# Masked multi-head attention followed by graph-attention layers with feed-forward blocks

A Trainium2 kernel in raw Bass, and a series of changes to it. Each change is traced through the code, then its result is given.

The first part computes multi-head attention graph by graph, in groups of four graphs, with graph number i = GROUP * t + j. TensorE makes transposes, projections, scores and output products in PSUM, ScalarE takes the exponentials and copies, VectorE does masking, normalisation and the residual, and GpSimd builds masks and applies the layer norms. Each compute engine walks the groups in pairs through `steps`, with double-buffered qk, v, probs and x tiles, while the next group's projections are slotted between the current graphs' products. Explicit counting semaphores order the engines; some of them begin at START so that the first wait on a buffer is already met. The second part runs L layers of graph attention with a GELU feed-forward block and layer norms in the same style.

## The inputs

The reference program's inputs, by name, type and shape:

~~~text
x: float32 [64, 128, 256]
adj: int32 [64, 128, 128]
L0_gnn_Wq: float32 [256, 256]
L0_gnn_Wk: float32 [256, 256]
L0_gnn_Wv: float32 [256, 256]
L0_gnn_Wo: float32 [256, 256]
L1_gnn_attn_w: float32 [3, 512]
L1_gnn_attn_b: float32 [3]
L1_gnn_W1: float32 [3, 256, 1024]
L1_gnn_b1: float32 [3, 1024]
L1_gnn_W2: float32 [3, 1024, 256]
L1_gnn_b2: float32 [3, 256]
L1_gnn_g1: float32 [3, 256]
L1_gnn_beta1: float32 [3, 256]
L1_gnn_g2: float32 [3, 256]
L1_gnn_beta2: float32 [3, 256]
~~~

## The kernel

This version passes the check below. Parts that the changes do not touch are left out, as marked.

~~~python
from contextlib import ExitStack
import concourse.bass as bass
from concourse import mybir
F32 = mybir.dt.float32
F32R = mybir.dt.float32r
I32 = mybir.dt.int32
ALU = mybir.AluOpType
ACT = mybir.ActivationFunctionType
P = 128
GROUP = 4
EPS = 1e-5
MASKED = -1e30
FFB = [0, 1, 2, 0, 1, 2, 0, 1]
START = 1
LOWEST = -3.0e38
def split_product(pe, out, w, x, w_of, x_of, ks=(0, 1)):
    terms = [(a, b, k) for k in ks for a, b in ((0, 0), (0, 1), (1, 0))]
    for n, (a, b, k) in enumerate(terms):
        last = pe.matmul(out, w_of(w[a], k), x_of(x[b], k), start=(n == 0 and k == 0),
                         stop=(n == len(terms) - 1 and k == 1))
    return last
def gnn_kernel(nc, x_in, adj, Wq, Wk, Wv, Wo, attn_w, attn_b, W1, b1, W2, b2, g1, beta1, g2, beta2, out):
    B, N, D = x_in.shape
    L, F = b1.shape
    NH = 8
    DK = D // NH
    KT = D // P
    FT = F // P
    NG = B // GROUP
    TOK = GROUP * N
    T = L * NG
    SCALE = 1.0 / float(DK) ** 0.5
    assert N == P and KT == 2 and TOK == 512 and FT == 8 and NG % 2 == 0
    hist = nc.dram_tensor("hist", [T + NG, GROUP, N, D], F32).ap()
    mask_hist = nc.dram_tensor("mask_hist", [NG, GROUP, N, N], F32).ap()
# ... lines 36 to 42 left out
    def block_of(dram, t):
        return dram[bass.ds(t, 1)].rearrange("o j p d -> p (o j) d")
    with ExitStack() as whole:
        def tensor_maker(ctx, stage=""):
            return lambda name, shape, dt=F32: ctx.enter_context(nc.sbuf_tensor(stage + name, shape, dt))
        def sem_maker(ctx):
            return lambda *names: [ctx.enter_context(nc.semaphore(n)) for n in names]
        sb, sems = tensor_maker(whole), sem_maker(whole)
        ps = whole.enter_context(nc.psum_tensor("ps", [P, 8, 512], F32))
# ... lines 52 to 65 left out
        XW = D + 2
# ... lines 67 to 76 left out
        def load_w1(e, layer):
            e.dma_start(w1_raw[:], W1[bass.ds(layer, 1)].rearrange("o (k p) f -> p (o k) f", p=P)).then_inc(w_ld, 16)
        def load_w2(e, layer):
            e.dma_start(w2_raw[:], W2[bass.ds(layer, 1)].rearrange("o (m p) d -> p (o m) d", p=P)).then_inc(w_ld, 16)
# ... lines 81 to 91 left out
        def hold_dve(e, sem, value):
            e.wait_ge(sem, value)
            n = holds["dve"] = holds["dve"] + 1
            e.memset(fence_dve[:, n:n + 1], 0.0)
        def hold_pool(e, sem, value):
            e.wait_ge(sem, value)
            n = holds["pool"] = holds["pool"] + 1
            e.tensor_tensor(fence_pool[:, n:n + 1], half_neg[:, 0:1], half_neg[:, 0:1], ALU.add)
        def layernorm_on_pool(e, chain, n0, stats, inv, y, dest, done=None):
            e.tensor_tensor(inv[:, 0, :], stats[:, :, 1], eps[:], ALU.add).then_inc(chain, 1)
            e.tensor_scalar(inv[:, 1, :], stats[:, :, 0], -1.0, None, ALU.mult).then_inc(chain, 1)
            e.wait_ge(chain, n0 + 1)
            e.tensor_tensor(inv[:, 2, :], inv[:, 0, :], half_neg[:], ALU.pow).then_inc(chain, 1)
            e.wait_ge(chain, n0 + 3)
            e.tensor_tensor(inv[:, 3, :], inv[:, 1, :], inv[:, 2, :], ALU.mult).then_inc(chain, 1)
            hold_pool(e, chain, n0 + 4)
            for j in range(GROUP):
                last = e.tensor_scalar(dest[:, j, :], y[:, j, 0:D], inv[:, 2, j:j + 1], inv[:, 3, j:j + 1],
                                       ALU.mult, ALU.add)
            last.then_inc(chain if done is None else done, 1)
        def ln_group(e, t, par):
            e.wait_ge(mv_out, t + 1)
            layernorm_on_pool(e, ln_chain, 4 * t, mv[par], inv, y[par], xo[par], ln_out)
            e.wait_ge(ln_out, START + t + 1)
        with ExitStack() as ctx:
# ... lines 117 to 126 left out
            mask1 = [sb(f"mask1_{i}", [P, GROUP, N]) for i in range(2)]
            xT = [sb("xT_hi", [P, KT, TOK], F32R), sb("xT_lo", [P, KT, TOK], F32R)]
            qk = [sb(f"qk{i}", [P, 4, TOK]) for i in range(2)]
            v = [sb(f"v{i}", [P, GROUP, D]) for i in range(2)]
            probs = [sb(f"probs{i}", [P, NH, N]) for i in range(2)]
            probsT = sb("probsT", [P, NH, N])
            peak = [sb(f"peak{i}", [P, NH]) for i in range(2)]
            neg_peak = [sb(f"neg_peak{i}", [P, NH]) for i in range(2)]
            den = [sb(f"den{i}", [P, NH]) for i in range(2)]
            rden = sb("rden", [P, NH])
            rden_cols = sb("rden_cols", [P, NH, DK])
            rdenT = sb("rdenT", [P, KT, N])
            att = sb("att", [P, KT, N])
            attT = [sb("attT_hi", [P, KT, N], F32R), sb("attT_lo", [P, KT, N], F32R)]
            stats = sb("a_stats", [P, GROUP, 6])
            wa_ld = sems("wqk_ld", "wvo_ld")
            wa_split, xq_ld = sems("wa_split", "xq_ld")
            x_ld = sems("x_ld_even", "x_ld_odd")
            (masks_made, xT_made, xT_hi_out, xT_lo_out, proj_made, proj_out, s_made, scored, peaked, exped,
             pT_made, pT_out_b, pT_out_a, pv_made, den_inv, rden_out, rdenT_made, rdenT_out, att_out,
             attT_hi_out, attT_lo_out, wo_made, y_out, bn_out, eye_made, eye_added) = sems(
                "masks_made", "xT_made", "xT_hi_out", "xT_lo_out", "proj_made", "proj_out", "s_made", "scored",
                "peaked", "exped", "pT_made", "pT_out_b", "pT_out_a", "pv_made", "den_inv", "rden_out",
                "rdenT_made", "rdenT_out", "att_out", "attT_hi_out", "attT_lo_out", "wo_made", "y_out", "bn_out",
                "eye_made", "eye_added")
            S = ps[:, 0:4, 0:2 * N]
            WO = ps[:, 0, 0:D]
            A = [ps[:, 4, :], ps[:, 5, :]]
            PB = [ps[:, 6, :], ps[:, 7, :]]
            def steps(e, body, first=0):
                with e.Fori(first, NG // 2 - 1) as q:
                    for par in range(2):
                        body(q, par, True, True)
                body(NG // 2 - 1, 0, True, False)
                body(NG // 2 - 1, 1, False, False)
            def graphs(q, par, a1):
                t = 2 * q + par
                for j in range(GROUP):
                    if j + 2 < GROUP:
                        yield j, GROUP * t + j, True, (True, t, par, j + 2)
                    else:
                        yield j, GROUP * t + j, a1 or j + 1 < GROUP, (a1, t + 1, 1 - par, j + 2 - GROUP)
            block = ctx.enter_context(nc.Block())
            @block.sync
            def _(e):
                def load(t, par):
                    e.dma_start(xl[par][:], block_of(x_g, t)).then_inc(x_ld[par], 16)
                    e.dma_start(adjl[par][:], block_of(adj_g, t)).then_inc(x_ld[par], 16)
                for sem in stored + mask1_st:
                    e.sem_inc(sem, START)
                e.dma_start(xq[:], block_of(x_g, 0)).then_inc(xq_ld, 16)
                for n, w in ((0, Wq), (1, Wk)):
                    e.dma_start(w_raw[:, n], w.rearrange("(k p) n -> p k n", p=P)).then_inc(wa_ld[0], 16)
                load(0, 0)
                load(1, 1)
                e.wait_ge(xT_made, 2)
                e.dma_start(xq[:], block_of(x_g, 1)).then_inc(xq_ld, 16)
                load_w1(e, 0)
                load_w2(e, 0)
                def body(q, par, more):
                    t = 2 * q + par
                    if more:
                        e.wait_ge(xT_made, 2 * (t + 2))
                        e.dma_start(xq[:], block_of(x_g, t + 2)).then_inc(xq_ld, 16)
                    e.wait_ge(masks_made, 2 * (t + 1))
                    e.dma_start(block_of(mask_hist, t), mask1[par][:]).then_inc(mask1_st[par], 16)
                    if more:
                        e.wait_ge(y_out, START + GROUP * (t + 1))
                        load(t + 2, par)
                    if not isinstance(t, int) or t < NG - 1:
                        e.wait_ge(ln_out, START + t + 1)
                        e.dma_start(block_of(hist, t), xo[par][:]).then_inc(stored[par], 16)
                with e.Fori(0, NG // 2 - 1) as q:
                    for par in range(2):
                        body(q, par, True)
                for t in range(2):
                    e.wait_ge(mask1_st[t], START + 16)
                    load_step(e, t, t, 0)
                body(NG // 2 - 1, 0, False)
                body(NG // 2 - 1, 1, False)
                for par in range(2):
                    e.wait_ge(mask1_st[par], START + 16 * (NG // 2))
            @block.gpsimd
            def _(e):
                e.memset(ident[:], 0.0).then_inc(eye_made, 1)
                e.wait_ge(eye_made, 1)
                e.affine_select(out=ident[:], in_=ident[:], compare_op=ALU.not_equal, fill=1.0, base=0,
                                pattern=[[-1, P]], channel_multiplier=1).then_inc(ident_set, 1)
                e.memset(eps[:], EPS)
                e.memset(half_neg[:], -0.5).then_inc(eye_made, 1)
                e.sem_inc(ln_out, START)
                e.wait_ge(eye_made, 2)
                e.wait_ge(ident_set, 1)
                def make_masks(q1, par, t1):
                    hold_pool(e, x_ld[par], 32 * (q1 + 1))
                    e.tensor_scalar(mask[par][:], adjl[par][:], 0.0, MASKED, ALU.is_equal, ALU.mult).then_inc(masks_made, 1)
                    e.tensor_scalar(adj_f[:], adjl[par][:], 1.0, None, ALU.mult).then_inc(eye_added, 1)
                    e.wait_ge(eye_added, 2 * t1 + 1)
                    for j in range(GROUP):
                        ins = e.tensor_tensor(eye_sum[:, j, :], adj_f[:, j, :], ident[:], ALU.add)
                    ins.then_inc(eye_added, 1)
                    hold_pool(e, eye_added, 2 * t1 + 2)
                    hold_pool(e, mask1_st[par], START + 16 * q1)
                    e.tensor_scalar(mask1[par][:], eye_sum[:], 0.0, MASKED, ALU.is_le, ALU.mult).then_inc(masks_made, 1)
                make_masks(0, 0, 0)
                e.wait_ge(const_ld, 16 * (5 + 3 * L))
                e.tensor_tensor(affine[:, :, 2, :], affine[:, :, 1, :], b2_rows[:], ALU.add).then_inc(aff_set, 1)
                def body(q, par, a1, a2):
                    t = 2 * q + par
                    if a1:
                        e.wait_ge(masks_made, 2 * (t + 1))
                        e.wait_ge(peaked, GROUP * t + 1)
                        make_masks(q + (par + 1) // 2, 1 - par, t + 1)
                    if isinstance(t, int) and t == NG - 1:
                        return
                    e.wait_ge(stored[par], START + 16 * q)
                    ln_group(e, t, par)
                steps(e, body)
            @block.tensor
            def _(e):
                e.wait_ge(ident_set, 1)
                def transpose_x(t1, k):
                    if k == 0:
                        e.wait_ge(xq_ld, 16 * (t1 + 1))
                    if not isinstance(t1, int) or t1:
                        e.wait_ge(proj_out, 6 * t1 - 1 + k)
                    for j in range(GROUP):
                        mm = e.transpose(A[k][:, j * N:(j + 1) * N], xq[:, j, k * P:(k + 1) * P], ident[:])
                    mm.then_inc(xT_made, 1)
                def project(t1, par, n, parts=(0, 1)):
                    bank = A[n % 2]
                    if n == 0 and 0 in parts:
                        e.wait_ge(xT_hi_out, 2 * (t1 + 1))
                        e.wait_ge(xT_lo_out, 2 * (t1 + 1))
                    if n >= 2 and 0 in parts:
                        e.wait_ge(proj_out, 6 * t1 + n - 1)
                    if n < 4:
                        mm = split_product(e, bank, (w_hi, w_lo), xT,
# ... lines 265 to 272 left out
                    if 1 in parts:
                        mm.then_inc(proj_made, 1)
                def scores(i, par, j):
                    for h in range(NH):
                        r, c = h % 4, h // 4
                        rows = slice(DK * r, DK * (r + 1))
                        mm = e.matmul(S[:, r, c * N:(c + 1) * N], qk[par][rows, 2 * c, j * N:(j + 1) * N],
                                      qk[par][rows, 2 * c + 1, j * N:(j + 1) * N], start=True, stop=True)
                    mm.then_inc(s_made, 1)
                def fill(t, par, j, half, a1, a2, parts=(0, 1)):
                    if j < 3 and a1:
                        project(t + 1, 1 - par, 2 * j + half, parts)
                    if j == 3 and half == 0 and a2:
                        for k in parts:
                            transpose_x(t + 2, k)
                def output_product(i, has2):
                    if has2:
                        e.wait_ge(scored, i + 3)
                    e.wait_ge(y_out, START + i)
                    e.wait_ge(attT_hi_out, i + 1)
                    e.wait_ge(attT_lo_out, i + 1)
                    split_product(e, WO, attT, (w_hi, w_lo), lambda x, k: x[:, k, :],
                                  lambda w, k: w[:, 3, k, :]).then_inc(wo_made, 1)
                def body(q, par, a1, a2, before=True):
                    t = 2 * q + par
                    for j, i, has1, (has2, t2, par2, j2) in graphs(q, par, a1):
                        e.wait_ge(exped, 2 * i + 1)
                        e.wait_ge(rdenT_out, START + i)
                        for h in range(4, 8):
                            mm = e.transpose(PB[1][:, (h - 4) * N:(h - 3) * N], probs[j % 2][:, h, :], ident[:])
                        mm.then_inc(pT_made, 1)
                        fill(t, par, j, 0, a1, a2, parts=(0,))
                        e.wait_ge(exped, 2 * i + 2)
                        e.wait_ge(att_out, START + i)
                        for h in range(4):
                            mm = e.transpose(PB[0][:, h * N:(h + 1) * N], probs[j % 2][:, h, :], ident[:])
                        mm.then_inc(pT_made, 1)
                        fill(t, par, j, 0, a1, a2, parts=(1,))
                        if j or before:
                            output_product(i - 1, has1)
                        e.wait_ge(pT_out_b, i + 1)
                        e.wait_ge(rden_out, i + 1)
                        for k in range(KT):
                            mm = e.transpose(PB[1][:, k * N:(k + 1) * N],
                                             rden_cols[:, 4 * k:4 * k + 4].rearrange("p h d -> p (h d)"), ident[:])
                        mm.then_inc(rdenT_made, 1)
                        e.wait_ge(pT_out_a, i + 1)
                        for h in range(NH):
                            rows = slice(DK * (h % 4), DK * (h % 4 + 1))
                            mm = e.matmul(PB[0][rows, h // 4 * N:(h // 4 + 1) * N], v[par][:, j, h * DK:(h + 1) * DK],
                                          probsT[:, h, :], start=True, stop=True)
                        mm.then_inc(pv_made, 1)
                        if has2:
                            e.wait_ge(scored, i + 2)
                            e.wait_ge(y_out, START + i)
                            if j2 == 0:
                                e.wait_ge(proj_out, 6 * t2 + 4)
                            scores(i + 2, par2, j2)
                        fill(t, par, j, 1, a1, a2)
                for k in range(KT):
                    transpose_x(0, k)
                for n in range(6):
                    e.wait_ge(wa_split, 2 if n < 4 else 4)
                    project(0, 0, n)
                scores(0, 0, 0)
                for k in range(KT):
                    transpose_x(1, k)
                e.wait_ge(scored, 1)
                scores(1, 0, 1)
                body(0, 0, True, True, before=False)
                body(0, 1, True, True)
                steps(e, body, first=1)
                output_product(B - 1, False)
            @block.scalar
            def _(e):
                e.sem_inc(rdenT_out, START)
                for n, w in ((2, Wv), (3, Wo)):
                    e.dma_start(w_raw[:, n], w.rearrange("(k p) n -> p k n", p=P)).then_inc(wa_ld[1], 16)
                def on_all(c):
                    return c.rearrange("(o l) d -> o l d", o=1).to_broadcast([P, L, D])
                def xT_hi(t1, k):
                    e.wait_ge(xT_made, 2 * t1 + k + 1)
                    e.copy(xT[0][:, k, :], A[k]).then_inc(xT_hi_out, 1)
                def proj_copy(t1, par, n):
                    e.wait_ge(proj_made, 6 * t1 + n + 1)
                    dest = qk[par][:, n, :] if n < 4 else v[par][:, 2 * (n - 4):2 * (n - 3), :].rearrange("p j d -> p (j d)")
                    e.copy(dest, A[n % 2]).then_inc(proj_out, 1)
                def exps(i, b, half):
                    for h in range(4 - 4 * half, 8 - 4 * half):
                        ins = e.activation(probs[b][:, h, :], probs[b][:, h, :], ACT.Exp, bias=neg_peak[b][:, h:h + 1],
                                           scale=SCALE, accum_out=den[b][:, h:h + 1])
                    ins.then_inc(exped, 1)
                def body(q, par, a1, a2):
                    t = 2 * q + par
                    for j, i, has1, _ in graphs(q, par, a1):
                        if j > 0 and a1:
                            proj_copy(t + 1, 1 - par, 2 * (j - 1))
                            proj_copy(t + 1, 1 - par, 2 * (j - 1) + 1)
                        e.wait_ge(pT_made, 2 * i + 1)
                        e.copy(probsT[:, 4:8, :].rearrange("p h n -> p (h n)"), PB[1]).then_inc(pT_out_b, 1)
                        if j == 3 and a2:
                            for k in range(KT):
                                xT_hi(t + 2, k)
                        if has1 and j < 3:
                            e.wait_ge(peaked, i + 2)
                            exps(i + 1, (j + 1) % 2, 0)
                        e.wait_ge(rdenT_made, i + 1)
                        e.copy(rdenT[:], PB[1][:, 0:D].rearrange("p (k n) -> p k n", k=KT)).then_inc(rdenT_out, 1)
                        if has1:
                            if j == 3:
                                e.wait_ge(peaked, i + 2)
                                exps(i + 1, (j + 1) % 2, 0)
                            exps(i + 1, (j + 1) % 2, 1)
                for k in range(KT):
                    xT_hi(0, k)
                for n, c in ((0, g1), (1, beta1), (3, g2), (4, beta2)):
                    e.dma_start(affine[:, :, n, :], on_all(c)).then_inc(const_ld, 16)
                e.dma_start(b2_rows[:], on_all(b2)).then_inc(const_ld, 16)
                with nc.allow_non_contiguous_dma(reason="columns of b1, once"):
                    for l in range(L):
                        e.dma_start(b1_cols[:, l, :], b1[l].rearrange("(m p) -> p m", p=P)).then_inc(const_ld, 16)
                        e.dma_start(g1_cols[:, l, :], g1[l].rearrange("(k p) -> p k", p=P)).then_inc(const_ld, 16)
                        e.dma_start(beta1_cols[:, l, :], beta1[l].rearrange("(k p) -> p k", p=P)).then_inc(const_ld, 16)
                for n in range(6):
                    proj_copy(0, 0, n)
                for k in range(KT):
                    xT_hi(1, k)
                e.wait_ge(peaked, 1)
                exps(0, 0, 0)
                exps(0, 0, 1)
                steps(e, body)
            @block.vector
            def _(e):
                e.sem_inc(y_out, START)
                e.sem_inc(att_out, START)
                def split_weights(n):
                    pair = slice(2 * n, 2 * n + 2)
                    e.wait_ge(wa_ld[n], 32)
                    e.tensor_copy(w_hi[:, pair], w_raw[:, pair]).then_inc(wa_split, 1)
                    e.wait_ge(wa_split, 2 * n + 1)
                    e.tensor_tensor(w_lo[:, pair], w_raw[:, pair], w_hi[:, pair].bitcast(F32), ALU.subtract).then_inc(wa_split, 1)
                def xT_lo(t1):
                    for k in range(KT):
                        e.wait_ge(xT_hi_out, 2 * t1 + k + 1)
                        e.tensor_tensor(xT[1][:, k, :], A[k], xT[0][:, k, :].bitcast(F32), ALU.subtract).then_inc(xT_lo_out, 1)
                def masked_scores(i, t_, par, j):
                    if j == 0:
                        e.wait_ge(masks_made, 2 * t_ + 1)
                    hold_dve(e, s_made, i + 1)
                    for h in range(NH):
                        r, c = h % 4, h // 4
                        ins = e.tensor_tensor_reduce(out=probs[j % 2][:, h, :], in0=S[:, r, c * N:(c + 1) * N],
                                                     in1=mask[par][:, j, :], scale=1.0, scalar=LOWEST,
                                                     op0=ALU.add, op1=ALU.max, accum_out=peak[j % 2][:, h:h + 1])
                    ins.then_inc(scored, 1)
                    e.wait_ge(scored, i + 1)
                    e.tensor_scalar(neg_peak[j % 2][:], peak[j % 2][:], -SCALE, None, ALU.mult).then_inc(peaked, 1)
                def statistics(i, par, j):
                    e.wait_ge(y_out, START + i + 1)
                    e.bn_stats(stats[:, j, :], y[par][:, j, :]).then_inc(bn_out, 1)
                    if j == GROUP - 1:
                        hold_dve(e, bn_out, i + 1)
                        for n in range(GROUP):
                            ins = e.bn_aggr(mv[par][:, n, :], stats[:, n, :])
                        ins.then_inc(mv_out, 1)
                def residual(q, i, par, j, before):
                    if j == 0:
                        if before:
                            e.wait_ge(ln_out, START + 2 * q + par - 1)
                        e.wait_ge(x_ld[par], 32 * (q + 1))
                    e.wait_ge(wo_made, i + 1)
                    e.tensor_tensor(y[par][:, j, :], WO, xl[par][:, j, :], ALU.add).then_inc(y_out, 1)
                def body(q, par, a1, a2, before=True):
                    t = 2 * q + par
                    for j, i, _, (has2, t2, par2, j2) in graphs(q, par, a1):
                        e.wait_ge(exped, 2 * i + 2)
                        e.reciprocal(rden[:], den[j % 2][:]).then_inc(den_inv, 1)
                        e.wait_ge(den_inv, i + 1)
                        e.tensor_copy(rden_cols[:], rden[:].rearrange("p (h o) -> p h o", o=1)
                                      .to_broadcast([P, NH, DK])).then_inc(rden_out, 1)
                        e.wait_ge(pT_made, 2 * i + 2)
                        e.tensor_copy(probsT[:, 0:4, :].rearrange("p h n -> p (h n)"), PB[0]).then_inc(pT_out_a, 1)
                        if j:
                            residual(q, i - 1, par, j - 1, before)
                            statistics(i - 1, par, j - 1)
                        elif before:
                            residual(q + par - 1, i - 1, 1 - par, GROUP - 1, True)
                            statistics(i - 1, 1 - par, GROUP - 1)
                        if j == 3 and a2:
                            xT_lo(t + 2)
                        e.wait_ge(rdenT_out, START + i + 1)
                        e.wait_ge(pv_made, i + 1)
                        e.scalar_tensor_tensor(out=att[:].rearrange("p k n -> p (k n)"), in0=PB[0][:, 0:D], scalar=0.0,
                                               in1=rdenT[:].rearrange("p k n -> p (k n)"), op0=ALU.max, op1=ALU.mult).then_inc(att_out, 1)
                        e.wait_ge(att_out, START + i + 1)
                        e.tensor_copy(attT[0][:], att[:]).then_inc(attT_hi_out, 1)
                        e.wait_ge(attT_hi_out, i + 1)
                        e.tensor_tensor(attT[1][:], att[:], attT[0][:].bitcast(F32), ALU.subtract).then_inc(attT_lo_out, 1)
                        if has2:
                            masked_scores(i + 2, t2, par2, j2)
                split_weights(0)
# ... lines 474 to 483 left out
        with ExitStack() as ctx:
            sb = tensor_maker(ctx, "gnn_")
            W = [sb("w1_hi", [P, KT, F], F32R), sb("w1_lo", [P, KT, F], F32R)]
            V = [sb("w2_hi", [P, FT, D], F32R), sb("w2_lo", [P, FT, D], F32R)]
# ... lines 488 to 528 left out
            AGG = [ps[:, 5, :], ps[:, 6, :]]
            TB = ps[:, 7, :]
            shift, z = [TB[:, GROUP * i:GROUP * (i + 1)] for i in range(2)]
            e2 = TB
            HT = [TB, AGG[0]]
            FIRST = (L - 1) * NG
            def steps(e, body, new_layer=lambda l: None, peel_layer_end=False, peel_last_layer=False):
                pairs = NG // 2
                with e.Fori(0, L - 1) as l:
                    new_layer(l)
                    with e.Fori(0, pairs - peel_layer_end) as p:
                        for par in range(2):
                            body(l * pairs + p, par, 3, False, 0)
                    if peel_layer_end:
                        for par in range(2):
                            body(l * pairs + (pairs - 1), par, 3, par == 1, 0)
                new_layer(L - 1)
                first = (L - 1) * pairs
                if peel_last_layer:
                    for par in range(2):
                        body(first, par, 3, False, 1 + par)
                with e.Fori(first + peel_last_layer, L * pairs - 2) as q:
                    for par in range(2):
                        body(q, par, 3, False, 3 if peel_last_layer else 0)
                for t in range(T - 4, T):
                    body(t // 2, t % 2, T - 1 - t, False, 3)
            def ahead(q, par, d):
                return 2 * q + (par + d), (par + d) % 2, q + (par + d) // 2
# ... lines 557 to 559 left out
                def load_fin(t, par):
                    e.dma_start(fin[par][:], block_of(hist, t - FIRST)).then_inc(fin_ld[par], 16)
# ... lines 562 to 614 left out
            def _(e):
# ... lines 616 to 664 left out
                def final_factors(t1, par1, reused):
                    n = t1 - FIRST
                    e.wait_ge(mv3_out, n + 1)
                    e.tensor_tensor(inv3[:, 0, :], mv3[:, :, 1], eps[:], ALU.add).then_inc(ln3, 1)
                    if reused:
                        e.wait_ge(fin_out, START + n - 1)
                    e.wait_ge(ln3, 3 * n + 1)
                    e.tensor_tensor(affine3[par1][:, 0, :], inv3[:, 0, :], half_neg[:], ALU.pow).then_inc(ln3, 1)
                    e.tensor_scalar(inv3[:, 1, :], mv3[:, :, 0], -1.0, None, ALU.mult).then_inc(ln3, 1)
                    e.wait_ge(ln3, 3 * n + 3)
                    e.tensor_tensor(affine3[par1][:, 1, :], inv3[:, 1, :], affine3[par1][:, 0, :], ALU.mult).then_inc(norm3_out, 1)
                def body(q, par, more, layer_end, final):
                    if more >= 1:
                        t1, p1, _ = ahead(q, par, 1)
                        ln_attention(t1, p1)
                    if final >= 2:
                        t1, p1, _ = ahead(q, par, -1)
                        final_factors(t1, p1, final == 3)
                    if layer_end:
                        split_w2_lo(layer_of(2 * q + par + 1))
                    ln_ffn(2 * q + par, par, q, final >= 1)
                    if final >= 1:
                        final_sum(2 * q + par, par, q)
# ... lines 688 to 692 left out
            def _(e):
                def probs_T(t1):
                    e.wait_ge(p_out, t1 + 1)
                    for j in range(GROUP):
                        mm = e.transpose(TB[:, j * N:(j + 1) * N], e1[:, j, :], ident[:])
                    mm.then_inc(pT_made, 1)
                def aggregate(t1, par1, j):
                    if j == 0:
                        e.wait_ge(pT_out, t1 + 1)
                    if j >= 2:
                        e.wait_ge(y1_out, GROUP * t1 + j - 1)
                    e.matmul(AGG[j % 2][:, 0:XW], pT[:, j, :], x[par1][:, j, :], start=True, stop=True).then_inc(agg_made, 1)
                def spread_sj(t2):
                    e.wait_ge(aij_out, t2 + 1)
                    e.wait_ge(pT_out, t2 - 1)
                    for j in range(GROUP):
                        mm = e.transpose(TB[:, j * N:(j + 1) * N], s_j[:, j:j + 1].to_broadcast([P, N]), ident[:])
                    mm.then_inc(sjT_made, 1)
                def transpose_h(t1):
                    e.wait_ge(n1_out, t1 + 1)
                    for k in range(KT):
                        for j in range(GROUP):
                            mm = e.transpose(HT[k][:, j * N:(j + 1) * N], n1[:, j, k * P:(k + 1) * P], ident[:])
                        mm.then_inc(hT_made, 1)
                def ffn2(t, j, more):
                    e.wait_ge(y2_out, START + GROUP * t + (j - 1 if j >= 2 else 0))
                    terms = [(m, a, b) for m in range(FT) for a, b in ((0, 0), (0, 1), (1, 0))]
                    for n, (m, a, b) in enumerate(terms):
# ... lines 721 to 726 left out
                        mm = e.matmul(FF2[j % 2], g[a][:, m, j * N:(j + 1) * N], V[b][:, m, :],
                                      start=(n == 0), stop=(n == len(terms) - 1))
                    mm.then_inc(ff2_made, 1)
                def body(q, par, more, layer_end, final):
                    t = 2 * q + par
                    t1, p1, _ = ahead(q, par, 1)
                    e.wait_ge(hT_hi_out, 2 * (t + 1))
                    e.wait_ge(hT_lo_out, 2 * (t + 1))
                    if more >= 1:
                        probs_T(t1)
                    e.wait_ge(w1_split, 2 * (layer_of(t) + 1))
                    for m in range(FT):
                        if m >= 3:
                            e.wait_ge(g_lo_out, FT * t + m - 2)
                        split_product(e, FF1[FFB[m]], W, hT, lambda w, k: w[:, k, m * P:(m + 1) * P],
                                      lambda x_, k: x_[:, k, :]).then_inc(ff1_made, 1)
                        if more >= 1:
                            for j in {0: (0, 1), 3: (2,), 4: (3,)}.get(m, ()):
                                aggregate(t1, p1, j)
                        if more >= 2 and m == 5:
                            spread_sj(t + 2)
                    e.wait_ge(w2_split, 2 * (layer_of(t) + 1))
                    for j in range(GROUP):
                        ffn2(t, j, more)
                def first_spread(t2):
                    e.wait_ge(aij_out, t2 + 1)
                    for j in range(GROUP):
                        mm = e.transpose(TB[:, j * N:(j + 1) * N], s_j[:, j:j + 1].to_broadcast([P, N]), ident[:])
                    mm.then_inc(sjT_made, 1)
                e.wait_ge(x_ones, 2)
                first_spread(0)
# ... lines 758 to 766 left out
            def _(e):
                def copy_pT(t1):
                    e.wait_ge(pT_made, t1 + 1)
                    e.copy(pT[:].rearrange("p j n -> p (j n)"), TB).then_inc(pT_out, 1)
                def exps(t2):
                    e.wait_ge(bias_out, t2 + 1)
                    for j in range(GROUP):
                        e.activation(e1[:, j, :], u[:, j, :], ACT.Exp, bias=small[:, 2, j:j + 1])
                        ins = e.activation(e2[:, j * N:(j + 1) * N], u[:, j, :], ACT.Exp, bias=small[:, 3, j:j + 1], scale=0.2)
                    ins.then_inc(exp_out, 1)
                def gelu_table(n):
                    e.activation(warm[:, n:n + 1], half_neg[:, 0:1], ACT.Gelu)
                def hT_hi(t1):
                    l = layer_of(t1)
                    for k in range(KT):
                        gain, shift = g1_cols[:, bass.ds(l, 1), k], beta1_cols[:, bass.ds(l, 1), k]
                        e.wait_ge(hT_made, 2 * t1 + k + 1)
                        e.activation(hT[0][:, k, :], HT[k], ACT.Identity, bias=shift, scale=gain)
                        e.activation(HT[k], HT[k], ACT.Identity, bias=shift, scale=gain).then_inc(hT_hi_out, 1)
                def final_norm(t0, par):
                    e.wait_ge(norm3_out, START + t0 - FIRST + 1)
                    for j in range(GROUP):
                        ins = e.activation(fin[par][:, j, :], fin[par][:, j, :], ACT.Identity,
                                           bias=affine3[par][:, 1, j:j + 1], scale=affine3[par][:, 0, j:j + 1])
                    ins.then_inc(fin_out, 1)
                def split_w1_hi(l):
                    e.wait_ge(w_ld, 32 * (l + 1))
                    for k in range(KT):
                        e.copy(W[0][:, k, :], w1_raw[:, k, :]).then_inc(w1_hi_set, 1)
                def body(q, par, more, layer_end, final):
                    t = 2 * q + par
                    l = layer_of(t)
                    if par == 0:
                        gelu_table(0)
                    if more >= 1:
                        copy_pT(t + 1)
                    for m in range(FT):
                        e.wait_ge(ff1_made, 8 * t + m + 1)
                        bias = b1_cols[:, bass.ds(l, 1), m]
                        e.activation(g[0][:, m, :], FF1[FFB[m]], ACT.Gelu, bias=bias)
                        e.activation(FF1[FFB[m]], FF1[FFB[m]], ACT.Gelu, bias=bias).then_inc(gelu_out, 1)
                    if more >= 2:
                        exps(t + 2)
                    if final == 3:
                        final_norm(t - 2, par)
                    if layer_end:
                        split_w1_hi(layer_of(t + 1))
                    if more >= 1:
                        hT_hi(t + 1)
                        if par == 0:
                            gelu_table(1)
                split_w1_hi(0)
                exps(0)
                copy_pT(0)
                exps(1)
                hT_hi(0)
                steps(e, body, peel_layer_end=True, peel_last_layer=True)
                final_norm(T - 2, 0)
                final_norm(T - 1, 1)
            @block.vector
            def _(e):
                def attention_sums(t2, par2, half2, j):
                    if j == 0:
                        e.wait_ge(g_ld[par2], 32 * (half2 + 1))
                        if not isinstance(t2, int) or t2:
                            e.wait_ge(sjT_made, t2)
                    for n, s in ((0, s_i), (1, s_j)):
                        ins = e.tensor_tensor_reduce(out=junk[:, j, n, :], in0=x[par2][:, j, 0:D], in1=aw[par2][:, n, :],
                                                     scale=1.0, scalar=0.0, op0=ALU.mult, op1=ALU.add,
                                                     accum_out=s[:, j:j + 1])
                    if j == GROUP - 1:
                        ins.then_inc(aij_out, 1)
                def masked_sums(t2, par2, half2):
                    e.wait_ge(m_ld[par2], 32 * (half2 + 1))
                    hold_dve(e, sjT_made, t2 + 1)
                    for j in range(GROUP):
# ... lines 843 to 845 left out
                    ins.then_inc(u_out, 1)
                def attention_shifts(t2, par2):
                    e.wait_ge(aij_out, t2 + 1)
                    e.wait_ge(u_out, t2 + 1)
                    e.tensor_scalar(shift, s_i[:], ab[par2][:, 0:1], None, ALU.add).then_inc(bias_step, 1)
                    e.wait_ge(bias_step, 3 * t2 + 1)
                    e.tensor_tensor(z, shift, top[:], ALU.add)
                    e.tensor_tensor(small[:, 0, :], shift, top[:], ALU.add).then_inc(bias_step, 1)
                    e.wait_ge(bias_step, 3 * t2 + 2)
                    e.scalar_tensor_tensor(out=small[:, 1, :], in0=z, scalar=0.2, in1=small[:, 0, :],
                                           op0=ALU.mult, op1=ALU.max).then_inc(bias_step, 1)
                    e.wait_ge(bias_step, 3 * t2 + 3)
                    e.tensor_tensor(small[:, 2, :], shift, small[:, 1, :], ALU.subtract)
# ... lines 859 to 912 left out
                def body(q, par, more, layer_end, final):
                    t = 2 * q + par
                    t1, p1, _ = ahead(q, par, 1)
                    t2, p2, h2 = ahead(q, par, 2)
                    t3, p3, h3 = ahead(q, par, 3)
                    for m in range(FT):
                        gelu_lo(t, m)
                        if more >= 1 and m == 0:
                            e.wait_ge(n1_out, t1)
                        if more >= 1 and m < GROUP:
                            residual1(t1, p1, m)
                        if more >= 1 and 1 <= m <= GROUP:
                            stats1(t1, m - 1)
                        if more >= 1 and m == GROUP:
                            mean_variance1(t1)
                        if more >= 2 and m == 5:
                            masked_sums(t2, p2, h2)
                        if more >= 2 and m == 6:
                            attention_shifts(t2, p2)
                    residual2(t, par, 0)
                    if final >= 2:
                        final_statistics(q, par)
                    if more >= 2:
                        probs_max(t2)
                    residual2(t, par, 1)
                    if layer_end:
                        split_w1_lo(layer_of(t1), 0)
                    if more >= 3:
                        attention_sums(t3, p3, h3, 0)
                        attention_sums(t3, p3, h3, 1)
                    residual2(t, par, 2)
                    if layer_end:
                        split_w1_lo(layer_of(t1), 1)
                    if more >= 1:
                        hT_lo(t1)
                    if more >= 3:
                        attention_sums(t3, p3, h3, 2)
                        attention_sums(t3, p3, h3, 3)
                    for j in range(3):
                        stats2(t, j)
                    residual2(t, par, 3)
                    stats2(t, 3)
                    hold_dve(e, bn2_out, GROUP * (t + 1))
                    for j in range(GROUP):
                        ins = e.bn_aggr(mv2[:, j, :], st2[:, j, :])
                    ins.then_inc(mv2_out, 1)
# ... lines 959 to 986 left out
def kernel(**inputs):
# ... lines 988 to 995 left out
    for name in names:
        a = np.ascontiguousarray(inputs[name])
        arrays[f"in_{name}"] = a
        args.append(nc.dram_tensor(f"in_{name}", a.shape, mybir.dt.from_np(a.dtype), kind="ExternalInput").ap())
    out = nc.dram_tensor("out", arrays["in_x"].shape, F32, kind="ExternalOutput").ap()
# ... lines 1001 to 1004 left out
~~~

## The check

Each version is built for the chip and then run in the instruction-level simulator with its race detector on. The run must end, and the outputs must be finite and agree with the reference within bounds. A version can fail by a data race (a PSUM bank conflict among them), a semaphore race, a deadlock, NaN or inf, wrong values, a read of memory that it has not written, or a refusal by the build. The simulator fills memory that was never written with NaN and refuses most reads of bytes that still belong to an earlier tile.

## Change 1, to the kernel above

~~~diff
--- before.py
+++ after.py
@@ -329,6 +329,10 @@
                                 e.wait_ge(proj_out, 6 * t2 + 4)
                             scores(i + 2, par2, j2)
                         fill(t, par, j, 1, a1, a2)
+                        e.wait_ge(attT_hi_out, i + 1)
+                        e.wait_ge(attT_lo_out, i + 1)
+                        split_product(e, PB[0][:, 0:D], attT, (w_hi, w_lo), lambda x, k: x[:, k, :],
+                                      lambda w, k: w[:, 3, k, :]).then_inc(wo_made, 1)
                 for k in range(KT):
                     transpose_x(0, k)
                 for n in range(6):
@@ -339,10 +343,7 @@
                     transpose_x(1, k)
                 e.wait_ge(scored, 1)
                 scores(1, 0, 1)
-                body(0, 0, True, True, before=False)
-                body(0, 1, True, True)
-                steps(e, body, first=1)
-                output_product(B - 1, False)
+                steps(e, body)
             @block.scalar
             def _(e):
                 e.sem_inc(rdenT_out, START)
~~~

The tensor engine's body gains a second output product per graph, written to PB[0][:, 0:D] and counted on wo_made, and the peeled first calls and the final output_product give way to steps(e, body). Two things are to be checked: whether each count of wo_made stands for one product of an attT already written, and whether residual reads the bank that holds its own graph's product.

`steps(e, body)` runs with `first=0`, and `body` keeps its default `before=True`. Graph i = 0 of the first `Fori` trip therefore passes `if j or before:` and calls `output_product(-1, True)`. Its waits become `scored` at 2, which graph 0's `scores` call also needs, `y_out` at START - 1 = 0, and `attT_hi_out` and `attT_lo_out` at 0. The attT waits hold nothing. `attT[0]` is first written by VectorE's `e.tensor_copy(attT[0][:], att[:])`, behind `e.wait_ge(pv_made, i + 1)`, and TensorE raises `pv_made` to 1 only further down this same body. So `split_product` reads attT_hi before any instruction has written it.

`residual` for graph i waits for `wo_made` at i + 1 and reads `WO`, bank 0. The new product goes to `PB[0]`, bank 6, and also counts on `wo_made`. After graph 0's body the count is 2, but graph 0's product is in `PB[0]`, and `WO` has received only the product numbered -1, which graph 2's scores in bank 0 then overwrite. That is a second fault, but VectorE reaches `residual` for graph 0 in its graph 1, whereas the unwritten attT is read before graph 0's `pv_made`.

Verdict: it reads memory that it has not written, or goes out of bounds.

Result: the version read memory that it had not written, or went out of bounds.

~~~text
RuntimeError: Attempt to read data for sbuf tensor att_attT_hi (id: 66) accessed memory that's uninitialized
~~~

## Change 2, to the kernel above

~~~diff
--- before.py
+++ after.py
@@ -130,7 +130,6 @@
             v = [sb(f"v{i}", [P, GROUP, D]) for i in range(2)]
             probs = [sb(f"probs{i}", [P, NH, N]) for i in range(2)]
             probsT = sb("probsT", [P, NH, N])
-            peak = [sb(f"peak{i}", [P, NH]) for i in range(2)]
             neg_peak = [sb(f"neg_peak{i}", [P, NH]) for i in range(2)]
             den = [sb(f"den{i}", [P, NH]) for i in range(2)]
             rden = sb("rden", [P, NH])
@@ -142,11 +141,11 @@
             wa_ld = sems("wqk_ld", "wvo_ld")
             wa_split, xq_ld = sems("wa_split", "xq_ld")
             x_ld = sems("x_ld_even", "x_ld_odd")
-            (masks_made, xT_made, xT_hi_out, xT_lo_out, proj_made, proj_out, s_made, scored, peaked, exped,
+            (masks_made, xT_made, xT_hi_out, xT_lo_out, proj_made, proj_out, s_made, scored, exped,
              pT_made, pT_out_b, pT_out_a, pv_made, den_inv, rden_out, rdenT_made, rdenT_out, att_out,
              attT_hi_out, attT_lo_out, wo_made, y_out, bn_out, eye_made, eye_added) = sems(
                 "masks_made", "xT_made", "xT_hi_out", "xT_lo_out", "proj_made", "proj_out", "s_made", "scored",
-                "peaked", "exped", "pT_made", "pT_out_b", "pT_out_a", "pv_made", "den_inv", "rden_out",
+                "exped", "pT_made", "pT_out_b", "pT_out_a", "pv_made", "den_inv", "rden_out",
                 "rdenT_made", "rdenT_out", "att_out", "attT_hi_out", "attT_lo_out", "wo_made", "y_out", "bn_out",
                 "eye_made", "eye_added")
             S = ps[:, 0:4, 0:2 * N]
@@ -219,7 +218,7 @@
                 e.wait_ge(ident_set, 1)
                 def make_masks(q1, par, t1):
                     hold_pool(e, x_ld[par], 32 * (q1 + 1))
-                    e.tensor_scalar(mask[par][:], adjl[par][:], 0.0, MASKED, ALU.is_equal, ALU.mult).then_inc(masks_made, 1)
+                    e.tensor_scalar(mask[par][:], adjl[par][:], 0.0, -MASKED, ALU.is_equal, ALU.mult).then_inc(masks_made, 1)
                     e.tensor_scalar(adj_f[:], adjl[par][:], 1.0, None, ALU.mult).then_inc(eye_added, 1)
                     e.wait_ge(eye_added, 2 * t1 + 1)
                     for j in range(GROUP):
@@ -235,7 +234,7 @@
                     t = 2 * q + par
                     if a1:
                         e.wait_ge(masks_made, 2 * (t + 1))
-                        e.wait_ge(peaked, GROUP * t + 1)
+                        e.wait_ge(scored, GROUP * t + 1)
                         make_masks(q + (par + 1) // 2, 1 - par, t + 1)
                     if isinstance(t, int) and t == NG - 1:
                         return
@@ -360,7 +359,7 @@
                 def exps(i, b, half):
                     for h in range(4 - 4 * half, 8 - 4 * half):
                         ins = e.activation(probs[b][:, h, :], probs[b][:, h, :], ACT.Exp, bias=neg_peak[b][:, h:h + 1],
-                                           scale=SCALE, accum_out=den[b][:, h:h + 1])
+                                           scale=-1.0, accum_out=den[b][:, h:h + 1])
                     ins.then_inc(exped, 1)
                 def body(q, par, a1, a2):
                     t = 2 * q + par
@@ -374,13 +373,13 @@
                             for k in range(KT):
                                 xT_hi(t + 2, k)
                         if has1 and j < 3:
-                            e.wait_ge(peaked, i + 2)
+                            e.wait_ge(scored, i + 2)
                             exps(i + 1, (j + 1) % 2, 0)
                         e.wait_ge(rdenT_made, i + 1)
                         e.copy(rdenT[:], PB[1][:, 0:D].rearrange("p (k n) -> p k n", k=KT)).then_inc(rdenT_out, 1)
                         if has1:
                             if j == 3:
-                                e.wait_ge(peaked, i + 2)
+                                e.wait_ge(scored, i + 2)
                                 exps(i + 1, (j + 1) % 2, 0)
                             exps(i + 1, (j + 1) % 2, 1)
                 for k in range(KT):
@@ -397,7 +396,7 @@
                     proj_copy(0, 0, n)
                 for k in range(KT):
                     xT_hi(1, k)
-                e.wait_ge(peaked, 1)
+                e.wait_ge(scored, 1)
                 exps(0, 0, 0)
                 exps(0, 0, 1)
                 steps(e, body)
@@ -408,6 +407,14 @@
                 def split_weights(n):
                     pair = slice(2 * n, 2 * n + 2)
                     e.wait_ge(wa_ld[n], 32)
+                    if n == 0:
+                        e.tensor_scalar(w_hi[:, 0], w_raw[:, 0], -SCALE, None, ALU.mult)
+                        e.tensor_copy(w_hi[:, 1], w_raw[:, 1]).then_inc(wa_split, 1)
+                        e.wait_ge(wa_split, 1)
+                        e.scalar_tensor_tensor(out=w_lo[:, 0], in0=w_raw[:, 0], scalar=-SCALE, in1=w_hi[:, 0].bitcast(F32),
+                                               op0=ALU.mult, op1=ALU.subtract)
+                        e.tensor_tensor(w_lo[:, 1], w_raw[:, 1], w_hi[:, 1].bitcast(F32), ALU.subtract).then_inc(wa_split, 1)
+                        return
                     e.tensor_copy(w_hi[:, pair], w_raw[:, pair]).then_inc(wa_split, 1)
                     e.wait_ge(wa_split, 2 * n + 1)
                     e.tensor_tensor(w_lo[:, pair], w_raw[:, pair], w_hi[:, pair].bitcast(F32), ALU.subtract).then_inc(wa_split, 1)
@@ -422,11 +429,9 @@
                     for h in range(NH):
                         r, c = h % 4, h // 4
                         ins = e.tensor_tensor_reduce(out=probs[j % 2][:, h, :], in0=S[:, r, c * N:(c + 1) * N],
-                                                     in1=mask[par][:, j, :], scale=1.0, scalar=LOWEST,
-                                                     op0=ALU.add, op1=ALU.max, accum_out=peak[j % 2][:, h:h + 1])
+                                                     in1=mask[par][:, j, :], scale=1.0, scalar=-LOWEST,
+                                                     op0=ALU.add, op1=ALU.min, accum_out=neg_peak[j % 2][:, h:h + 1])
                     ins.then_inc(scored, 1)
-                    e.wait_ge(scored, i + 1)
-                    e.tensor_scalar(neg_peak[j % 2][:], peak[j % 2][:], -SCALE, None, ALU.mult).then_inc(peaked, 1)
                 def statistics(i, par, j):
                     e.wait_ge(y_out, START + i + 1)
                     e.bn_stats(stats[:, j, :], y[par][:, j, :]).then_inc(bn_out, 1)
~~~

The factor -SCALE moves into the split of Wq, the mask turns positive, the row maximum becomes a minimum accumulated straight into neg_peak, and peak and peaked go. Two things are to be checked: whether weights, mask, reduction and exps agree in sign and scale, and whether scored and exped order every write of neg_peak and probs against the reads in exps.

`w_hi[:, 0]` and `w_lo[:, 0]` now sum to -SCALE times Wq, and index 1 still sums to Wk, so `S` holds minus the scaled score s. The mask adds -MASKED = 1e30 where adj is 0, and the minimum starting at -LOWEST = 3e38 leaves -max(s) in `neg_peak`. `exps` forms -1.0 * probs + neg_peak = s - max(s), at most 0, and near -1e30 where masked. A wholly masked row gives 1e30 on both sides, hence 0. Signs and scale agree. `wa_split` still goes 1, 2, as the waits for 2 and for 2 * n + 1 = 3 expect.

Eight reduces write `probs[j % 2]` and `neg_peak[j % 2]`, and the last one increments `scored`; VectorE's queue is strict FIFO. `exps(i + 1, ...)` waits for `scored` at i + 2. In the other direction, `masked_scores(i + 2, ...)` reuses graph i's parity, and VectorE has by then waited for `exped` at 2i + 2, both halves of `exps`, and `pT_made` at 2i + 2, both transposes. GpSimd's wait for `scored` at 4t + 1 follows graph 4t - 1, the last reader of the mask it overwrites.

Verdict: it passes the check.

Result: the version passed the check.

## Change 3, to the kernel above

~~~diff
--- before.py
+++ after.py
@@ -404,7 +404,6 @@
             @block.vector
             def _(e):
                 e.sem_inc(y_out, START)
-                e.sem_inc(att_out, START)
                 def split_weights(n):
                     pair = slice(2 * n, 2 * n + 2)
                     e.wait_ge(wa_ld[n], 32)
~~~

The vector engine no longer adds START to att_out at its beginning, while every wait on att_out stays as printed. Two things are to be checked: whether the tensor engine's wait_ge(att_out, START + i) can be met before graph i's transposes into PB[0], and whether the vector engine's wait_ge(att_out, START + i + 1) is met by the increments issued before it.

`att_out` now starts at 0, and its only increment in the attention part is the one on VectorE's `scalar_tensor_tensor`. In graph 0 TensorE transposes heads 4 to 7, which brings `pT_made` to 1. Then it meets `e.wait_ge(att_out, START + i)`, which asks for 1, ahead of the transposes of heads 0 to 3 into `PB[0]`.

VectorE's graph 0 writes `rden_cols` and then waits for `pT_made` at 2i + 2 = 2, before its copy of `PB[0]`. The second count comes from the transposes that TensorE is holding back. The `scalar_tensor_tensor` that would raise `att_out` stands after that wait. So TensorE waits for `att_out`, VectorE for `pT_made`, and each needs the other. ScalarE joins them at `rdenT_made` at 1, which TensorE issues later, and GpSimd at `mv_out`.

VectorE's own `e.wait_ge(att_out, START + i + 1)` is a second fault: it asks for 2 directly after the increment that makes 1. It is never reached, because the circle closes earlier in graph 0.

Verdict: it deadlocks.

Result: the version deadlocked.

~~~text
DeadlockException: Deadlock detected!
simulate(): machine quiescent with 32 timeline(s) still parked — deadlock:
  core 0 I-2019: parked on SemWait { wait: SyncWait { sync_type: semaphore, id: 137, ant_name: Some("rdenT_made"), wait_mode: sem_ge_reg, wait_value: None, wait_reg: Some("Activation_tmp_2016") }, receive_overhead_ns: 8 }
  core 0 I-2020: parked on DeviceAcquire { device: Engine { engine: Activation, component: WAIT_STAGE }, role: OTHER, parts: DeviceParts { mask: 65535, mode: 0 } }
  core 0 I-2021: parked on DeviceAcquire { device: Engine { engine: Activation, component: WAIT_STAGE }, role: OTHER, parts: DeviceParts { mask: 65535, mode: 0 } }
  core 0 I-2022: parked on DeviceAcquire { device: Engine { engine: Activation, component: WAIT_STAGE }, role: OTHER, parts: DeviceParts { mask: 65535, mode: 0 } }
[cut]
~~~

## Change 4, on top of change 2

~~~diff
--- before.py
+++ after.py
@@ -307,8 +307,6 @@
                             mm = e.transpose(PB[0][:, h * N:(h + 1) * N], probs[j % 2][:, h, :], ident[:])
                         mm.then_inc(pT_made, 1)
                         fill(t, par, j, 0, a1, a2, parts=(1,))
-                        if j or before:
-                            output_product(i - 1, has1)
                         e.wait_ge(pT_out_b, i + 1)
                         e.wait_ge(rden_out, i + 1)
                         for k in range(KT):
@@ -323,11 +321,14 @@
                         mm.then_inc(pv_made, 1)
                         if has2:
                             e.wait_ge(scored, i + 2)
-                            e.wait_ge(y_out, START + i)
                             if j2 == 0:
                                 e.wait_ge(proj_out, 6 * t2 + 4)
                             scores(i + 2, par2, j2)
                         fill(t, par, j, 1, a1, a2)
+                        e.wait_ge(attT_hi_out, i + 1)
+                        e.wait_ge(attT_lo_out, i + 1)
+                        split_product(e, PB[0][:, 0:D], attT, (w_hi, w_lo), lambda x, k: x[:, k, :],
+                                      lambda w, k: w[:, 3, k, :]).then_inc(wo_made, 1)
                 for k in range(KT):
                     transpose_x(0, k)
                 for n in range(6):
~~~

The per-graph output product moves to the end of its own graph and into PB[0][:, 0:D], and scores no longer waits on y_out; residual and the closing output_product stay. Two things are to be checked: whether WO, which residual reads, holds graph i's product once wo_made reaches i + 1, and whether PB[0][:, 0:D] keeps that product until it is consumed.

With D = 256 and N = 128, `WO = ps[:, 0, 0:D]` covers exactly `S[:, 0, :]`, the scores of heads 0 and 4. Each graph's product now goes to `PB[0]`, bank 6, so when `wo_made` reaches 1, `residual` for graph 0 reads graph 2's scores out of bank 0. That value is wrong, and the access is also unordered. In graph 1 VectorE copies `PB[0]`, raising `pT_out_a` to 2, and next issues that `residual`. TensorE, released by `pT_out_a` at 2, issues the PV matmuls and then `scores(i + 2, par2, j2)` for graph 3. The wait left there is `scored` at 3, which `masked_scores` reached in VectorE's graph 0. No wait on `y_out` stands before it any more, so the matmul of head 0 can write bank 0 while `residual` reads it.

`PB[0][:, 0:D]` is written after `attT_lo_out` at i + 1, hence after VectorE's read of it. No printed instruction consumes the product there, and the next graph's transposes overwrite it. The wrong sum would show only in the outputs; the race on bank 0 is met first, in graph 1.

Verdict: it fails with a data race.

Result: the version failed with a data race.

~~~text
PsumBankConflict: PSUM bank conflict (core 0): PE WRITE(ps) and the earlier DVE READ(ps) both use PSUM bank 0, partitions 0-31, and nothing orders them: the earlier instruction is DVE instruction #71 and engine PE is only synchronized with DVE instructions through #70. Two engines may not access one 2048-byte PSUM bank within the same 32-partition quadrant at the same time, reads included and whether or not their bytes overlap (here partitions 0-127 on DVE and 0-127 on PE): the bank is one single-ported RAM per partition and the hardware does not arbitrate. On trn2 the NEFF runs to completion and NRT reports TRAINIUM_NC_ERROR_TYPE_PSUM_COLLISION (NRT_EXEC_COMPLETED_WITH_ERR, code 1004), a colliding read can return corrupted data and a colliding Activation or DVE write is mostly dropped; measured for every pairing of a PE write, an Activation read or write and a DVE read or write in one block, clean across quadrants and across banks. Order the two with a semaphore wait, or put them on different banks. (neuron-cc's scheduler fences such pairs, in a pass concourse does not run; Tile serializes the accesses to each PSUM bank.)
[cut]
~~~

## Change 5, on top of change 2

~~~diff
--- before.py
+++ after.py
@@ -218,15 +218,21 @@
                 e.wait_ge(ident_set, 1)
                 def make_masks(q1, par, t1):
                     hold_pool(e, x_ld[par], 32 * (q1 + 1))
-                    e.tensor_scalar(mask[par][:], adjl[par][:], 0.0, -MASKED, ALU.is_equal, ALU.mult).then_inc(masks_made, 1)
-                    e.tensor_scalar(adj_f[:], adjl[par][:], 1.0, None, ALU.mult).then_inc(eye_added, 1)
+                    for j in range(GROUP):
+                        ins = e.tensor_scalar(mask[par][:, j, :], adjl[par][:, j, :], 0.0, -MASKED, ALU.is_equal, ALU.mult)
+                    ins.then_inc(masks_made, 1)
+                    for j in range(GROUP):
+                        ins = e.tensor_scalar(adj_f[:, j, :], adjl[par][:, j, :], 1.0, None, ALU.mult)
+                    ins.then_inc(eye_added, 1)
                     e.wait_ge(eye_added, 2 * t1 + 1)
                     for j in range(GROUP):
                         ins = e.tensor_tensor(eye_sum[:, j, :], adj_f[:, j, :], ident[:], ALU.add)
                     ins.then_inc(eye_added, 1)
                     hold_pool(e, eye_added, 2 * t1 + 2)
                     hold_pool(e, mask1_st[par], START + 16 * q1)
-                    e.tensor_scalar(mask1[par][:], eye_sum[:], 0.0, MASKED, ALU.is_le, ALU.mult).then_inc(masks_made, 1)
+                    for j in range(GROUP):
+                        ins = e.tensor_scalar(mask1[par][:, j, :], eye_sum[:, j, :], 0.0, MASKED, ALU.is_le, ALU.mult)
+                    ins.then_inc(masks_made, 1)
                 make_masks(0, 0, 0)
                 e.wait_ge(const_ld, 16 * (5 + 3 * L))
                 e.tensor_tensor(affine[:, :, 2, :], affine[:, :, 1, :], b2_rows[:], ALU.add).then_inc(aff_set, 1)
~~~

In make_masks, the three whole-tile tensor_scalar instructions become loops over GROUP slices, with one increment on the last slice of each loop. Two things are to be checked: whether the increment on the last slice covers the writes of all earlier slices for the readers of mask, adj_f and mask1, and whether masks_made and eye_added still rise by the amounts their waits expect.

Each loop issues four slices `[:, j, :]`, which together cover the [P, GROUP, N] tile of the single instruction before. The Trainium skill, page "GPSIMD Engine Reference", states that each core handles its own 16 partitions of every instruction, that a core may start the next one early, and that an instruction completes when all eight cores are done. Each core takes its queue in order, so slice 3 completing on all cores means slices 0 to 2 are complete on all partitions. VectorE reads `mask` after `masks_made` at 2 * t_ + 1, the `eye_sum` loop reads `adj_f` after `eye_added` at 2 * t1 + 1, and the store reads `mask1` after `masks_made` at 2 * (t + 1). Each count covers all four slices.

Only the last `ins` of a loop carries an increment. Per group `masks_made` still rises by 2, and `eye_added` by 2, matching 2 * t1 + 1 and 2 * t1 + 2. The overwrite guards, `scored` for `mask` and `hold_pool(e, mask1_st[par], START + 16 * q1)` for `mask1`, stand before the first slice of their loops.

Verdict: it passes the check.

Result: the version passed the check.

## Change 6, to the kernel above

~~~diff
--- before.py
+++ after.py
@@ -150,7 +150,9 @@
                 "rdenT_made", "rdenT_out", "att_out", "attT_hi_out", "attT_lo_out", "wo_made", "y_out", "bn_out",
                 "eye_made", "eye_added")
             S = ps[:, 0:4, 0:2 * N]
-            WO = ps[:, 0, 0:D]
+            PV = ps[:, 0, 2 * N:2 * N + D]
+            RD = ps[:, 1, 2 * N:2 * N + D]
+            WO = ps[:, 2, 2 * N:2 * N + D]
             A = [ps[:, 4, :], ps[:, 5, :]]
             PB = [ps[:, 6, :], ps[:, 7, :]]
             def steps(e, body, first=0):
~~~

WO moves from the start of bank 0 to the upper half of bank 2, and two views named PV and RD are defined beside it, with all instructions and waits unchanged. Two things are to be checked: whether the new WO stays inside its bank and clear of S, and whether start=True matmuls of scores and split_product in bank 2 leave each other's results intact.

With N = 128 and D = 256, `WO` spans columns 256:512 of bank 2 and ends exactly at the bank's 512. `S` takes columns 0:256 of banks 0 to 3, so no bytes are shared. `output_product` and `residual` both use the name `WO` and move together; no printed instruction uses `PV` or `RD`.

The Trainium skill, page "PSUM — Partial Sum Buffer", says a start clears the written bits of the whole bank but not its data. A `scores` matmul is a single start-and-stop write. The six matmuls of `split_product` accumulate back to back in TensorE's program order, with no `scores` between them. So neither changes the other's sums.

Engines are kept apart in bank 2 as well. `output_product(i, ...)` waits for `scored` at i + 3, after VectorE's reads of graph i + 2's scores, and for `y_out` at START + i. `scores(i + 2, ...)` waits for `y_out` at START + i, after `residual` of graph i - 1 read `WO`. For the last two products the `scored` wait is skipped, but the product of graph B - 3 already waited for `scored` at B.

Verdict: it passes the check.

Result: the version passed the check.
